# A change to a kernel

A Trainium2 kernel in raw Bass. Each change is traced through the code before it is run; then its result is given, and at the end why.

## The inputs

From the reference program:

~~~python
kernel_name = 'mk_flamingo_gated_d2_seqx_r8_337f64'
~~~

The reference program's inputs, by name, type and shape:

~~~text
x: float32 [16, 64, 512]
ctx_4096: float32 [16, 64, 512]
mask_BxSxS2_ff0: float32 [16, 64, 64]
g_xattn: float32 [2]
g_ffn: float32 [2]
L0_xattn_Wq: float32 [64, 64]
L0_xattn_bq: float32 [64]
L0_xattn_Wk: float32 [64, 64]
L0_xattn_bk: float32 [64]
L0_xattn_Wv: float32 [64, 64]
L0_xattn_bv: float32 [64]
L0_ffn_weight: float32 [512, 512]
L0_ffn_bias: float32 [512]
L0_ffn_centroids: float32 [64, 512]
L0_ffn_assignments: int32 [512]
L1_xattn_wq: float32 [512, 4096]
L1_xattn_wk: float32 [512, 1024]
L1_xattn_wv: float32 [512, 1024]
L1_xattn_wo: float32 [4096, 512]
L1_ffn_w_gate: float32 [256, 512]
L1_ffn_s_wgate: float32 [256]
L1_ffn_w_up: float32 [256, 512]
L1_ffn_s_wup: float32 [256]
L1_ffn_w_down: float32 [512, 256]
L1_ffn_s_wdown: float32 [512]
L1_ffn_inv_gate: float32 [512]
L1_ffn_inv_up: float32 [512]
L1_ffn_inv_inter: float32 [256]
~~~

## The kernel

This version passes the check below. Parts that the changes do not touch are left out, as marked.

~~~python
from contextlib import ExitStack
import numpy as np
import concourse.bass as bass
from concourse import mybir
F32 = mybir.dt.float32
F32R = mybir.dt.float32r
BF16 = mybir.dt.bfloat16
I32 = mybir.dt.int32
ALU = mybir.AluOpType
ACT = mybir.ActivationFunctionType
AX = mybir.AxisListType
P = 128
B, S, D = 16, 64, 512
TOKENS = B * S
TILES = TOKENS // P
# ... lines 16 to 21 stand in the diff
GH = HEADS // KV_HEADS
INNER = 256
# ... lines 24 to 26 left out
def row_sums(nc, dve, c, t, s_sum, s_mv, n):
    nc.vector.bn_stats(c["bn6"][:, t, :], c["x_sb"][:, t, :]).then_inc(s_sum, 1)
    dve.wait_ge(s_sum, n + 1)
    nc.vector.bn_aggr(c["mv"][:, t, :], c["bn6"][:, t, :]).then_inc(s_mv, 1)
def variance_eps(nc, c, s_var):
    nc.vector.tensor_scalar(c["veps"][:, :], c["mv"][:, :, 1], LN_EPS, None, ALU.add).then_inc(s_var, 1)
def inverse_deviation(nc, pool, c, s_var, s_rstd):
    pool.wait_ge(s_var, 1)
    nc.gpsimd.tensor_tensor(c["rstd"][:, :, 0], c["veps"][:, :], c["mhalf"][:, :], ALU.pow)\
      .then_inc(s_rstd, 1)
# ... lines 37 to 42 stand in the diff
        def bank(name):
            return ctx.enter_context(nc.psum_tensor(name, [P, 512], F32))
        def sem(name):
            return ctx.enter_context(nc.semaphore(name))
# ... lines 47 to 52 left out
        xn = sb("xn0", [P, D])
# ... lines 54 to 66 left out
        TP = [bank("TP0"), bank("TP1")]
        OB = bank("OB")
        s_x = [sem(f"x{t}_loaded") for t in range(TILES)]
        s_wq, s_wv, s_par, s_ctx = sem("w_qk_loaded"), sem("w_v_loaded"), sem("params_loaded"), sem("ctx_loaded")
        s_zero = sem("weights_zeroed")
        s_tg = sem("gates_ready")
        s_sum, s_mv, s_var, s_rstd = sem("sums_ready"), sem("mean_var_ready"), sem("var_ready"), sem("rstd_ready")
        s_wqk, s_chi, s_clo = sem("w_qk_split"), sem("ctx_hi_ready"), sem("ctx_lo_ready")
        s_xn = sem("xn_ready")
        s_qk, qk_hi, qk_free = sem("qk_done"), sem("qk_hi_ready"), sem("qk_free")
        s_v, s_vsb = sem("v_done"), sem("v_ready")
        s_r = sem("r_done")
# ... lines 79 to 84 stand in the diff
        VALUE = 6
        block = ctx.enter_context(nc.Block())
        @block.sync
        def _(sp):
            ctx_b = d["ctx"].rearrange("(t b p) n -> t p b n", b=2, p=S)
            def load_ctx(t):
                for h in range(2):
                    sp.dma_start(ctx_two[S * h:S * h + S, :, :], ctx_b[t, :, :, :]).then_inc(s_ctx, 16)
            load_ctx(0)
            for t in range(TILES):
                sp.dma_start(x_sb[:, t, :], d["x"][P * t:P * t + P, :]).then_inc(s_x[t], 16)
# ... lines 96 to 104 left out
        def _(act):
# ... lines 106 to 124 left out
            def tile(t, behind, ahead):
                for u in range(8):
                    act.wait_ge(s_max, 8 * t + u + 1)
                    nc.scalar.activation(prob[:, u % 4, :], RR[u % 3][:, :], ACT.Exp,
                                         bias=nmax[:, u:u + 1], accum_out=zsum[:, u:u + 1])\
# ... lines 130 to 137 left out
                    if u in CTX_SPLIT and ahead:
                        ctx_round(t + 1, CTX_SPLIT.index(u))
                    if u == PROJECT_A and ahead:
# ... lines 141 to 152 stand in the diff
            with act.Fori(1, TILES - 1) as t:
                tile(t, True, True)
# ... lines 155 to 160 stand in the diff
            nc.vector.memset(c["mhalf"][:, :], -0.5).then_inc(s_zero, 1)
            def normalize(t):
                nc.vector.tensor_scalar(xn[:, :], x_sb[:, t, :], mv[:, t, 0:1], rstd[:, t, :],
                                        ALU.subtract, ALU.mult).then_inc(s_xn, 1)
            def qk_rest(t, n):
                dve.wait_ge(qk_hi, 4 * t + n + 1)
                b, is_k = n // 2, n % 2
                if is_k:
                    nc.vector.scalar_tensor_tensor(out=k_lo[:, b, :], in0=QK[1][:, :],
                                                   scalar=b_qk[:, 1:2], in1=k_hi[:, b, :],
                                                   op0=ALU.add, op1=ALU.subtract).then_inc(qk_free, 1)
# ... lines 172 to 175 left out
            def value(t):
                dve.wait_ge(s_v, t + 1)
                nc.vector.tensor_tensor(v_sb[:, :, :], OB[:, :].rearrange("p (j c) -> p j c", j=KC),
                                        bv[:, :, :].rearrange("p b c -> p (b c)").unsqueeze(1)
                                        .broadcast_to([P, KC, P]), ALU.add).then_inc(s_vsb, 1)
# ... lines 181 to 235 left out
            dve.wait_ge(s_mv, TILES)
# ... lines 237 to 242 left out
            with dve.Fori(1, TILES - 1) as t:
                tile(t, True, True)
# ... lines 245 to 255 stand in the diff
                pool.wait_ge(s_chi, 2 * t + b + 1)
                nc.gpsimd.tensor_tensor(ctx_stk[S:P, b, :], ctx_two[S:P, b, :], ctx_stk[S:P, b, :],
                                        ALU.subtract).then_inc(s_clo, 1)
            def tile(t, ahead):
                for u in range(8):
# ... lines 261 to 263 left out
                    nc.gpsimd.tensor_tensor(prob[:, u % 4, :], prob[:, u % 4, :],
                                            rz[:, u:u + 1].broadcast_to([P, D]), ALU.mult).then_inc(s_p, 1)
# ... lines 266 to 271 stand in the diff
            pool.wait_ge(s_zero, 2)
            inverse_deviation(nc, pool, c, s_var, s_rstd)
# ... lines 274 to 279 stand in the diff
                b, w = n // 2, n % 2
                pe.wait_ge(s_clo, 2 * t + b + 1)
                if not first:
# ... lines 283 to 286 left out
            def values(t, first):
                pe.wait_ge(s_xn, t + 1)
                if not first:
                    pe.wait_ge(s_upd, t)
                for j in range(KC):
                    mm = nc.tensor.matmul(OB[:, j * P:(j + 1) * P], xn[:, j * P:(j + 1) * P], w_v[:, :],
# ... lines 293 to 305 left out
            def transposes(t, u, behind):
                pe.wait_ge(s_p, 8 * t + u + 1)
                if u >= 2 or behind:
                    pe.wait_ge(pt_act if u % 2 else pt_dve, 4 * t + u // 2)
                for j in range(KC):
                    mm = nc.tensor.transpose(TP[u % 2][:, j * P:(j + 1) * P],
                                             prob[:, u % 4, j * P:(j + 1) * P], ident[:, :])
                mm.then_inc(s_t, 1)
# ... lines 314 to 351 left out
                transposes(TILES - 1, u, True)
            outputs(TILES - 1)
# ... lines 354 to 361 stand in the diff
        def sb(name, shape, dt=F32):
            return ctx.enter_context(nc.sbuf_tensor(name, shape, dt))
        def bank(name):
# ... lines 365 to 374 stand in the diff
        dense = sb("dense", [P, TILES, D])
        nmax = sb("nmax1", [P, 2])
# ... lines 377 to 380 left out
        hits = sb("hits", [P, 2, CLUSTERS])
        hit_sum = sb("hit_sum", [P, CLUSTERS])
# ... lines 383 to 391 stand in the diff
        TP = [bank("TP0_"), bank("TP1_")]
# ... lines 393 to 402 stand in the diff
                                             sem("rz_ready"), sem("hits_ready"))
# ... lines 404 to 423 stand in the diff
                                     ACT.Copy).then_inc(s_hi, 1)
            def softmax(t, p):
                act.wait_ge(s_maxt, t + 1)
                act.wait_ge(s_dense, 2 * t + 1)
                nc.scalar.activation(e_cl[:, p, :], DA[p][:, 0:CLUSTERS], ACT.Exp,
                                     bias=nmax_t[:, p:p + 1], scale=INV_TEMPERATURE,
# ... lines 430 to 437 left out
                softmax(TILES - 2 + p, p)
        @block.vector
# ... lines 440 to 456 stand in the diff
            def split(t, p):
                dve.wait_ge(s_hi, t + 1)
                nc.vector.tensor_tensor(xt_lo[:, p, :, :], TP[p][:, :].rearrange("p (k t) -> p k t", k=KC),
                                        xt_hi[:, p, :, :], ALU.subtract).then_inc(s_lo, 1)
            def softmax_and_bias(t, p):
# ... lines 462 to 471 left out
            def hit(t, p):
# ... lines 473 to 484 left out
                nc.vector.tensor_tensor(row_gate[:, t, :], row_hit[:, p:p + 1], tg[:, 2:3], ALU.mult)\
                  .then_inc(s_gate, 1)
            for p in range(2):
# ... lines 488 to 500 stand in the diff
            dve.wait_ge(s_cnt, 1)
            nc.vector.tensor_scalar(selected[:, :], CNT[0:CLUSTERS, 0:P], 0.0, None, ALU.is_gt)\
# ... lines 503 to 506 left out
            for t in range(TILES):
                nc.vector.scalar_tensor_tensor(out=dense[:, t, :], in0=dense[:, t, :],
                                               scalar=row_gate[:, t, :], in1=ROW[:, :],
                                               op0=ALU.mult, op1=ALU.mult).then_inc(s_gated, 1)
                if t >= 2:
                    dve.wait_ge(s_upd, t - 1)
                    row_sums(nc, dve, c, t - 2, s_sum_, s_mv, t - 2)
            for t in range(TILES - 2, TILES):
# ... lines 515 to 537 stand in the diff
                pe.wait_ge(s_xn, t + 1)
                for k in range(KC):
                    mm = nc.tensor.transpose(TP[p][:, k * P:(k + 1) * P], xn[:, p, k * P:(k + 1) * P],
                                             ident[:, :])
                mm.then_inc(s_t, 1)
            def products(t, p):
                pe.wait_ge(s_lo, t + 1)
                for k in range(KC):
                    for n, (x, w) in enumerate(((xt_lo, w_hi), (xt_hi, w_lo), (xt_hi, w_hi))):
                        first, last = k == 0 and n == 0, k == KC - 1 and n == 2
                        nc.tensor.matmul(DA[p][:, 0:HALF], x[:, p, k, :], w[:, k, 0:HALF],
                                         start=first, stop=last)
                        mm = nc.tensor.matmul(DB[p][:, 0:HALF], x[:, p, k, :], w[:, k, HALF:W],
                                              start=first, stop=last)
# ... lines 552 to 558 stand in the diff
            with pe.Fori(1, TILES // 2 - 1) as i:
                for p in range(2):
# ... lines 561 to 569 left out
            nc.tensor.matmul(CNT[0:CLUSTERS, 0:P], hit_sum[:, :], ones[:, :], start=True, stop=True)\
              .then_inc(s_cnt, 1)
            pe.wait_ge(s_sel, 1)
# ... lines 573 to 629 stand in the diff
        ("o", 0, 12), ("o", 1, 13), ("o", 2, 14), ("o", 3, 15)]
PIECES = len(OWN) + len(NEXT)
RING = 4
# ... lines 633 to 636 left out
def piece_own(gp, kind, n):
    return PIECES * gp + len(NEXT) + [p[:2] for p in OWN].index((kind, n)) + 1
def piece_first(gp, kind, n):
# ... lines 640 to 648 stand in the diff
        def bank(name):
            return ctx.enter_context(nc.psum_tensor(name, [P, 512], F32))
        def sem(name):
# ... lines 652 to 659 stand in the diff
        wo = [sb(f"wo_{h}", [P, 2, GH, D], F32R) for h in ("hi", "lo")]
        v_stk = sb("v_stk", [P, B, 2 * DH], F32R)
        k_rot = sb("k_rot", [P, TOKENS])
# ... lines 663 to 670 stand in the diff
        nmax = sb("nmax2", [P, 4])
        zsum = sb("zsum2", [P, 4])
        rz = sb("rz2", [P, 4])
        pt_hi = sb("pt_hi", [P, 512], F32R)
        pt_lo = sb("pt_lo", [P, 512], F32R)
        ot_hi = sb("ot_hi", [P, GH, P], F32R)
# ... lines 677 to 684 stand in the diff
        s_masked, s_max, s_exp, s_rz, s_p = (sem("masked_ready"), sem("max_ready"), sem("exp_done"),
                                             sem("rz_ready"), sem("p_ready"))
# ... lines 687 to 718 stand in the diff
                if ahead:
                    for r, (kind, n, _) in enumerate(NEXT):
                        stream(gp + 1, PIECES * gp, PIECES + r, 2 * gp + 2, kind, n)
# ... lines 722 to 724 left out
        def raw_piece(place, kind):
            src = raw[:, place % RING, :]
# ... lines 727 to 737 left out
        def _(pool):
            def split(base, place, parity, kind, n):
                hi, lo = target(parity, kind, n)
                pool.wait_ge(s_hi, base + place + 1)
                nc.gpsimd.tensor_tensor(lo, raw_piece(place, kind), hi, ALU.subtract).then_inc(s_piece, 1)
# ... lines 743 to 770 left out
            with pool.Fori(0, PAIRS - 1) as gp:
                pair(gp, True)
            pair(PAIRS - 1, False)
# ... lines 774 to 780 stand in the diff
                    nc.scalar.activation(e_sb[:, r, :], masked[:, r, :], ACT.Exp, bias=nmax[:, r:r + 1],
                                         accum_out=zsum[:, r:r + 1]).then_inc(s_exp, 1)
            def round_pt(N):
                act.wait_ge(s_t, N + 1)
                nc.scalar.activation(pt_hi[:, :], TB[:, :], ACT.Copy).then_inc(s_pthi, 1)
            def round_ot(N):
                act.wait_ge(s_pv, N + 1)
                nc.scalar.activation(ot_hi[:, :, :].rearrange("p h (b q) -> p b h q", b=2),
                                     PB[:, :].rearrange("p (b h q) -> p b h q", b=2, h=GH),
                                     ACT.Copy).then_inc(s_othi, 1)
            def round_v(gp, tile):
                act.wait_ge(s_v, 8 * gp + tile + 1)
                for b in range(2):
                    rows = slice(S * b, S * b + S)
                    nc.scalar.activation(v_stk[rows, 2 * tile + b, :], VB[rows, 0:2 * DH], ACT.Copy)\
                      .then_inc(s_vhi, 1)
            def round_piece(base, place, parity, kind, n):
                slot = place % RING
# ... lines 799 to 808 stand in the diff
                    if n >= 1:
# ... lines 810 to 827 left out
            with act.Fori(0, PAIRS - 1) as gp:
                pair(gp, True)
# ... lines 830 to 836 stand in the diff
                v = src[:, :].rearrange("p (b s) -> p b s", s=S)
                a = rope_a[:, :].rearrange("p (b s) -> p b s", s=S)
                b = rope_b[:, :].rearrange("p (b s) -> p b s", s=S)
                if not first:
                    dve.wait_ge(s_rot, job)
                nc.vector.tensor_tensor(a, v, cos.broadcast_to([P, 8, S]), ALU.mult).then_inc(s_parts, 1)
                for h in range(2):
                    rows, other = slice(S * h, S * h + S), slice(S * (1 - h), S * (1 - h) + S)
                    nc.vector.tensor_tensor(b[other], v[rows], sin[rows].broadcast_to([S, 8, S]), ALU.mult)\
                      .then_inc(s_parts, 1)
            def rope_q(job, M, h, first=False):
                dve.wait_ge(s_q, M + 1)
                rope_parts(job, QB[h % 2], 0, first)
            def rope_k(job, K):
                dve.wait_ge(s_k, K + 1)
                rope_parts(job, KB, 1)
            def rest_v(gp, tile):
                dve.wait_ge(s_vhi, 2 * (8 * gp + tile) + 2)
                for b in range(2):
                    rows, other = slice(S * b, S * b + S), slice(S * (1 - b), S * (1 - b) + S)
                    nc.vector.tensor_tensor(v_stk[other, 2 * tile + b, :], VB[rows, 0:2 * DH],
                                            v_stk[rows, 2 * tile + b, :], ALU.subtract).then_inc(s_vlo, 1)
# ... lines 859 to 867 left out
            def normalize(N, n):
                dve.wait_ge(s_exp, 4 * N + 4)
                nc.vector.reciprocal(rz[:, :], zsum[:, :]).then_inc(s_rz, 1)
                dve.wait_ge(s_rz, N + 1)
                if n:
                    dve.wait_ge(s_t, N)
                nc.vector.tensor_tensor(p_dup[:, :, :, :], e_sb[:, :, :].unsqueeze(2).broadcast_to([P, 4, 2, S]),
                                        rz[:, :].unsqueeze(2).unsqueeze(3).broadcast_to([P, 4, 2, S]),
                                        ALU.mult).then_inc(s_p, 1)
            def rest_pt(N):
                dve.wait_ge(s_pthi, N + 1)
                nc.vector.tensor_tensor(pt_lo[:, :], TB[:, :], pt_hi[:, :], ALU.subtract).then_inc(s_ptlo, 1)
            def rest_ot(N):
                dve.wait_ge(s_othi, N + 1)
                nc.vector.tensor_tensor(ot_lo[:, :, :].rearrange("p h (b q) -> p b h q", b=2),
                                        PB[:, :].rearrange("p (b h q) -> p b h q", b=2, h=GH),
                                        ot_hi[:, :, :].rearrange("p h (b q) -> p b h q", b=2),
                                        ALU.subtract).then_inc(s_otlo, 1)
            def accumulate(N, tile):
                dve.wait_ge(s_o, N + 1)
# ... lines 888 to 899 stand in the diff
            def pair(gp, ahead):
                for n in range(SLOTS):
                    N = SLOTS * gp + n
# ... lines 903 to 920 left out
                N = SLOTS * gp + SLOTS
# ... lines 922 to 935 left out
        def _(pe):
# ... lines 937 to 940 left out
            def query(out, half, h):
                cols = slice(512 * half, 512 * half + 512)
                for k in range(KC):
                    mm = three(out, [w[:, h, k, :] for w in wq], [x[:, k, cols] for x in (xt_hi, xt_lo)],
                               k == 0, k == KC - 1)
                mm.then_inc(s_q, 1)
            def key(half):
                cols = slice(512 * half, 512 * half + 512)
                for k in range(KC):
                    mm = three(KB[:, :], [w[:, k, :] for w in wk], [x[:, k, cols] for x in (ctx_hi, ctx_lo)],
                               k == 0, k == KC - 1)
                mm.then_inc(s_k, 1)
            def value(tile):
                cols = slice(P * tile, P * tile + P)
                for k in range(KC):
# ... lines 956 to 974 stand in the diff
                    pe.wait_ge(s_ptlo, N)
                for r in range(4):
                    mm = nc.tensor.transpose(TB[:, r * P:(r + 1) * P],
                                             p_dup[:, r, :, :].rearrange("p a k -> p (a k)"), ident[:, :])
                mm.then_inc(s_t, 1)
            def outputs(gp, N, n):
# ... lines 981 to 988 left out
                for h in range(GH):
                    mm = three(OB[:, :], [o[:, h, :] for o in (ot_hi, ot_lo)], [w[:, g, h, :] for w in wo],
# ... lines 991 to 1019 left out
            def pair(gp, ahead):
                for n in range(SLOTS):
                    N = SLOTS * gp + n
# ... lines 1023 to 1037 left out
                    if n in K_SLOTS and (n != 13 or ahead):
                        K = K_SLOTS.index(n) + 1
# ... lines 1040 to 1053 left out
                N = SLOTS * gp + SLOTS
# ... lines 1055 to 1061 left out
def quantised_swiglu(nc, d, c, out):
    x_sb, ident, tg = c["x_sb"], c["ident"], c["tg"]
    mv, rstd = c["mv"], c["rstd"]
    IC = INNER // P
    SMOOTH, QUANTISE, GATE_UP, INTER, DOWN = STAGES = range(5)
    with ExitStack() as ctx:
        def sb(name, shape, dt=F32):
            return ctx.enter_context(nc.sbuf_tensor(name, shape, dt))
        def bank(name):
            return ctx.enter_context(nc.psum_tensor(name, [P, 512], F32))
        def sem(name):
            return ctx.enter_context(nc.semaphore(name))
# ... lines 1074 to 1101 left out
        TQ = [bank("TG"), bank("TU")]
        GU = [bank("GU0"), bank("GU1")]
        TI, DN = bank("TI"), bank("DN")
        s_wgu, s_wd, s_small = sem("wgu_loaded"), sem("wd_loaded"), sem("small_loaded")
        s_whi, s_wlo = sem("w_hi_ready"), sem("w_lo_ready")
# ... lines 1107 to 1109 left out
        s_qm, s_clip, s_t, s_qt, s_mm = (sem("quantised"), sem("clipped"), sem("t_done"), sem("q_t_ready"),
                                         sem("gate_up_done"))
# ... lines 1112 to 1118 left out
        block = ctx.enter_context(nc.Block())
# ... lines 1120 to 1129 left out
        def _(sp):
            sp.dma_start(inv_gu[:, 1, :], d["inv_up"].partition_broadcast(P)).then_inc(s_inv, 16)
            for n, name in enumerate(("w_gateT", "w_upT")):
                sp.dma_start(wgu_raw[:, n, :, :], d[name].rearrange("(k p) n -> p k n", p=P)).then_inc(s_wgu, 16)
            sp.dma_start(wd_raw[:, :, :], d["w_downT"].rearrange("(k p) n -> p k n", p=P)).then_inc(s_wd, 16)
            out_t = out.rearrange("(t p) n -> t p n", p=P)
            with sp.Fori(0, TILES) as t:
                sp.wait_ge(s_x, t + 1)
                sp.dma_start(out_t[t, :, :], x_sb[:, t, :]).then_inc(s_out, 16)
            sp.wait_ge(s_out, 16 * TILES)
# ... lines 1140 to 1211 left out
            def normalize(t):
                nc.vector.tensor_scalar(xb[:, :], x_sb[:, t, :], mv[:, t, 0:1], rstd[:, t, :],
                                        ALU.subtract, ALU.mult).then_inc(s_xb, 1)
# ... lines 1215 to 1286 left out
        def _(pe):
            def transposes(t, p, first):
                pe.wait_ge(s_clip, t + 1)
                if not first:
                    pe.wait_ge(s_qt, 2 * t)
                for n in range(2):
                    for k in range(KC):
                        mm = nc.tensor.transpose(TQ[n][:, k * P:(k + 1) * P], qm[:, p, n, k * P:(k + 1) * P],
                                                 ident[:, :])
                mm.then_inc(s_t, 1)
# ... lines 1297 to 1311 left out
            def down(t):
                pe.wait_ge(s_wlo, 2)
                pe.wait_ge(s_qit, t + 1)
                for k in range(IC):
                    for h in (1, 0):
                        mm = nc.tensor.matmul(DN[:, :], qi_t[:, k, :], wd[h][:, k, :],
# ... lines 1318 to 1329 left out
def rope_tables(scale):
    inv = (1.0 / 10000.0 ** (np.arange(0, DH, 2, dtype=np.float32) / np.float32(DH))).astype(np.float32)
    ang = (np.arange(S, dtype=np.float32)[:, None] * inv[None, :]).astype(np.float32).T
# ... lines 1333 to 1338 stand in the diff
            return ctx.enter_context(nc.sbuf_tensor(name, shape, dt))
        c = {
            "x_sb": sb("x_sb", [P, TILES, D]),
            "ident": sb("ident", [P, P]),
            "tg": sb("tg", [P, 4]),
            "mv": sb("mv", [P, TILES, 2]),
            "veps": sb("veps", [P, TILES]),
            "rstd": sb("rstd", [P, TILES, 1]),
            "bn6": sb("bn6", [P, TILES, 6]),
            "mhalf": sb("mhalf", [P, TILES]),
# ... lines 1349 to 1358 stand in the diff
            quantised_swiglu(nc, d, c, out)
        else:
            with nc.semaphore("st") as st, nc.Block() as block:
                @block.sync
                def _(sp):
                    sp.dma_start(out.rearrange("(t p) n -> p t n", p=P), c["x_sb"][:, :, :]).then_inc(st, 16)
                    sp.wait_ge(st, 16)
# ... lines 1366 to 1406 left out
~~~

## The check

Each version is built for the chip and then run in the instruction-level simulator with its race detector on. The run must end, and the outputs must be finite and agree with the reference within bounds. A version can fail by a data race, a semaphore race, a deadlock, NaN or inf, wrong values, a read of memory that it has not written, or a refusal by the build. The simulator fills memory that was never written with NaN and refuses most reads of bytes that still belong to an earlier tile. The race detector takes semaphore waits and drains, with what follows from them, as order. Queue order serves between TensorE's matmuls and transposes, except in the row-tile case below; on another engine it does not order a compute instruction's write after an earlier compute instruction's read, whatever the distance. It also counts as data races, when nothing orders them, two engines on one PSUM bank and 32-partition quadrant, reads included; two matmuls from different row tiles of one tiling mode into one bank and quadrant; and two Pool instructions in which different Q7 cores both read or both write the same 16 partitions, the cores being counted from each operand's start partition. A wait on an engine's compute instruction covers its earlier compute instructions. Most reads of SBUF or PSUM bytes last written under another tensor's name are refused, padding included.

## Change 1, to the kernel above

~~~diff
--- before.py
+++ after.py
@@ -16,6 +16,7 @@
 KC = D // P
 LN_EPS = 1e-5
 CLUSTERS = 64
+W = CLUSTERS + D
 THRESHOLD = 0.01
 INV_TEMPERATURE = 10.0
 HEADS, KV_HEADS, DH = 32, 8, 128
@@ -37,6 +38,10 @@
 def channel_attention(nc, d, c):
     x_sb, ident, tg = c["x_sb"], c["ident"], c["tg"]
     mv, rstd = c["mv"], c["rstd"]
+    eighths = [c[n][:, :, :].rearrange("p k (h n) -> p (k h) n", h=TILES // KC)
+               for n in ("ctx_raw", "ctx_hi", "ctx_lo")]
+    ctx_raw, ctx_hi, ctx_lo = eighths
+    w_raw, w_hi, w_lo = c["w_raw"], c["w_hi"], c["w_lo"]
     with ExitStack() as ctx:
         def sb(name, shape, dt=F32):
             return ctx.enter_context(nc.sbuf_tensor(name, shape, dt))
@@ -79,6 +84,9 @@
         s_max, s_exp, s_rz, s_p = sem("max_ready"), sem("exp_done"), sem("rz_ready"), sem("prob_ready")
         s_t, pt_act, pt_dve = sem("t_done"), sem("pt_by_act"), sem("pt_by_dve")
         s_o, s_upd = sem("o_done"), sem("x_updated")
+        s_raw, s_thi, s_tlo = sem("ctxT_loaded"), sem("ctxT_hi_ready"), sem("ctxT_lo_ready")
+        s_w, s_whi, s_wlo = sem("w_loaded"), sem("w_hi_ready"), sem("w_lo_ready")
+        s_var2, s_rstd2 = sem("new_var_ready"), sem("new_rstd_ready")
         PROJECT_A, PROJECT_B = 4, 2
         CTX_SPLIT = (1, 5)
         UPDATE = 4
@@ -141,12 +149,19 @@
                         qk_round(t + 1, 0)
                     if u == PROJECT_A + 1 and ahead:
                         qk_round(t + 1, 1)
+                act.wait_ge(s_raw, 16)
+                nc.scalar.activation(ctx_hi[:, t, :], ctx_raw[:, t, :], ACT.Copy).then_inc(s_thi, 1)
             ctx_round(0, 0)
             act.wait_ge(s_wq, 32)
             nc.scalar.activation(w_qk_hi[:, :, :], w_qk[:, :, :], ACT.Copy).then_inc(s_wqk, 1)
             ctx_round(0, 1)
             qk_round(0, 0)
             qk_round(0, 1)
+            act.dma_start(c["ctx_raw"][:, :, :], d["ctxT"].rearrange("(k p) n -> p k n", p=P)).then_inc(s_raw, 16)
+            act.dma_start(w_raw[:, :, :], d["w_cl"].rearrange("(k p) n -> p k n", p=P)).then_inc(s_w, 16)
+            act.dma_start(c["bias0"][:, :], d["bias0"].partition_broadcast(P)).then_inc(c["s_small"], 16)
+            act.dma_start(c["assign_i"][:, :], d["assign"].partition_broadcast(CLUSTERS)).then_inc(c["s_small"], 16)
+            act.dma_start(c["cluster_id"][:, :], d["cluster_ids"]).then_inc(c["s_small"], 16)
             act.wait_ge(s_tg, 16)
             nc.scalar.activation(tg[:, :], tg[:, :], ACT.Tanh).then_inc(s_tg, 1)
             tile(0, False, True)
@@ -155,6 +170,8 @@
             tile(TILES - 1, True, False)
             for u in (5, 7):
                 evacuate(TILES - 1, u)
+            act.wait_ge(s_w, 16)
+            nc.scalar.activation(w_hi[:, :, :], w_raw[:, :, :], ACT.Copy).then_inc(s_whi, 1)
         @block.vector
         def _(dve):
             nc.vector.memset(w_v[:, :], 0.0).then_inc(s_zero, 1)
@@ -245,11 +262,16 @@
             tile(TILES - 1, True, False)
             inverse(TILES - 1, 7)
             evacuate(TILES - 1, 6)
+            dve.wait_ge(s_whi, 1)
+            nc.vector.tensor_tensor(w_lo[:, :, :], w_raw[:, :, :], w_hi[:, :, :], ALU.subtract)\
+              .then_inc(s_wlo, 1)
             update(TILES - 1)
             new_rows(TILES - 1)
             dve.wait_ge(s_sum, 2 * TILES)
             for t in range(TILES):
                 nc.vector.bn_aggr(mv[:, t, :], c["bn6"][:, t, :]).then_inc(s_mv, 1)
+            dve.wait_ge(s_mv, 2 * TILES)
+            variance_eps(nc, c, s_var2)
         @block.gpsimd
         def _(pool):
             def ctx_rest(t, b):
@@ -266,6 +288,9 @@
                     if u in CTX_SPLIT and ahead:
                         pool.wait_ge(s_p, 8 * t + u + 1)
                         ctx_rest(t + 1, CTX_SPLIT.index(u))
+                pool.wait_ge(s_thi, t + 1)
+                nc.gpsimd.tensor_tensor(ctx_lo[:, t, :], ctx_raw[:, t, :], ctx_hi[:, t, :],
+                                        ALU.subtract).then_inc(s_tlo, 1)
             ctx_rest(0, 0)
             ctx_rest(0, 1)
             pool.wait_ge(s_clo, 2)
@@ -274,6 +299,7 @@
             with pool.Fori(0, TILES - 1) as t:
                 tile(t, True)
             tile(TILES - 1, False)
+            inverse_deviation(nc, pool, c, s_var2, s_rstd2)
         @block.tensor
         def _(pe):
             def project(t, n, first=False):
@@ -354,8 +380,8 @@
 def clustered_linear(nc, d, c):
     x_sb, ident, tg = c["x_sb"], c["ident"], c["tg"]
     mv, rstd = c["mv"], c["rstd"]
-    ctx_hi, ctx_lo, ctx_raw = c["ctx_hi"], c["ctx_lo"], c["ctx_raw"]
-    W = CLUSTERS + D
+    w_hi, w_lo, bias, assign_i, cluster_id, s_small = (c[n] for n in ("w_hi", "w_lo", "bias0", "assign_i",
+                                                                      "cluster_id", "s_small"))
     HALF = W // 2
     DENSE_A = HALF - CLUSTERS
     with ExitStack() as ctx:
@@ -365,10 +391,6 @@
             return ctx.enter_context(nc.psum_tensor(name, [P, 512], F32))
         def sem(name):
             return ctx.enter_context(nc.semaphore(name))
-        w_raw = sb("w_raw", [P, KC, W])
-        w_hi = sb("w_hi", [P, KC, W], F32R)
-        w_lo = sb("w_lo", [P, KC, W], F32R)
-        bias = sb("bias0", [P, D])
         xn = sb("xn1", [P, 2, D])
         xt_hi = sb("xt_hi", [P, 2, KC, P], F32R)
         xt_lo = sb("xt_lo", [P, 2, KC, P], F32R)
@@ -383,9 +405,7 @@
         ones = sb("ones", [P, P])
         row_hit = sb("row_hit", [P, 2])
         row_gate = sb("row_gate", [P, TILES, 1])
-        assign_i = sb("assign_i", [CLUSTERS, D], I32)
         assign_f = sb("assign_f", [CLUSTERS, D])
-        cluster_id = sb("cluster_id", [CLUSTERS, 1])
         one_hot = sb("one_hot", [CLUSTERS, D])
         selected = sb("selected", [CLUSTERS, P])
         gated = sb("gated", [P, 2, D])
@@ -393,10 +413,6 @@
         DA = [bank("DA0"), bank("DA1")]
         DB = [bank("DB0"), bank("DB1")]
         CNT, ROW = bank("CNT"), bank("ROW")
-        s_w, s_small, s_raw = sem("w_loaded"), sem("small_loaded"), sem("ctxT_loaded")
-        s_whi, s_wlo = sem("w_hi_ready"), sem("w_lo_ready")
-        s_ctx = sem("ctx_split")
-        s_var, s_rstd = sem("var_ready"), sem("rstd_ready")
         s_xn, s_t, s_hi, s_lo = sem("xn_ready"), sem("t_done"), sem("xt_hi_ready"), sem("xt_lo_ready")
         s_mm, s_dense = sem("dense_done"), sem("dense_ready")
         s_max, s_maxt, s_exp, s_rz, s_hit = (sem("max_ready"), sem("max_scaled"), sem("exp_done"),
@@ -404,20 +420,15 @@
         s_row, s_gate, s_sum = sem("row_hit_ready"), sem("row_gate_ready"), sem("hit_sum_steps")
         s_const, s_af, s_oh = sem("consts_ready"), sem("assign_f_ready"), sem("one_hot_ready")
         s_cnt, s_sel, s_rowsel = sem("count_done"), sem("selected_ready"), sem("rowsel_done")
-        s_gated, s_upd, s_var2 = sem("gated_ready"), sem("x_updated"), sem("new_var_ready")
+        s_gated, s_upd = sem("gated_ready"), sem("x_updated")
         s_sum_, s_mv = sem("sums_ready"), sem("mean_var_ready")
+        s_var, s_rstd = sem("var_ready"), sem("rstd_ready")
         block = ctx.enter_context(nc.Block())
         @block.sync
         def _(sp):
-            sp.dma_start(w_raw[:, :, :], d["w_cl"].rearrange("(k p) n -> p k n", p=P)).then_inc(s_w, 16)
-            sp.dma_start(bias[:, :], d["bias0"].partition_broadcast(P)).then_inc(s_small, 16)
-            sp.dma_start(assign_i[:, :], d["assign"].partition_broadcast(CLUSTERS)).then_inc(s_small, 16)
-            sp.dma_start(cluster_id[:, :], d["cluster_ids"]).then_inc(s_small, 16)
-            sp.dma_start(ctx_raw[:, :, :], d["ctxT"].rearrange("(k p) n -> p k n", p=P)).then_inc(s_raw, 16)
+            load_ahead(sp, d, c)
         @block.scalar
         def _(act):
-            act.wait_ge(s_w, 16)
-            nc.scalar.activation(w_hi[:, :, :], w_raw[:, :, :], ACT.Copy).then_inc(s_whi, 1)
             def split(t, p):
                 act.wait_ge(s_t, t + 1)
                 nc.scalar.activation(xt_hi[:, p, :, :], TP[p][:, :].rearrange("p (k t) -> p k t", k=KC),
@@ -440,17 +451,6 @@
         def _(dve):
             nc.vector.memset(ones[:, :], 1.0).then_inc(s_const, 1)
             nc.vector.memset(hit_sum[:, :], 0.0).then_inc(s_const, 1)
-            variance_eps(nc, c, s_var)
-            dve.wait_ge(s_whi, 1)
-            nc.vector.tensor_tensor(w_lo[:, :, :], w_raw[:, :, :], w_hi[:, :, :], ALU.subtract)\
-              .then_inc(s_wlo, 1)
-            dve.wait_ge(s_small, 48)
-            nc.vector.tensor_copy(assign_f[:, :], assign_i[:, :]).then_inc(s_af, 1)
-            dve.wait_ge(s_af, 1)
-            nc.vector.tensor_scalar(one_hot[:, :], assign_f[:, :], cluster_id[:, 0:1], None,
-                                    ALU.is_equal).then_inc(s_oh, 1)
-            dve.wait_ge(s_rstd, 1)
-            dve.wait_ge(s_const, 2)
             def normalize(t, p):
                 nc.vector.tensor_scalar(xn[:, p, :], x_sb[:, t, :], mv[:, t, 0:1], rstd[:, t, :],
                                         ALU.subtract, ALU.mult).then_inc(s_xn, 1)
@@ -488,13 +488,25 @@
                 normalize(p, p)
             for p in range(2):
                 split(p, p)
-            with dve.Fori(0, TILES // 2 - 1) as i:
+            dve.wait_ge(s_small, 48)
+            nc.vector.tensor_copy(assign_f[:, :], assign_i[:, :]).then_inc(s_af, 1)
+            dve.wait_ge(s_af, 1)
+            nc.vector.tensor_scalar(one_hot[:, :], assign_f[:, :], cluster_id[:, 0:1], None,
+                                    ALU.is_equal).then_inc(s_oh, 1)
+            dve.wait_ge(s_const, 2)
+            for p in range(2):
+                normalize(p + 2, p)
+            def tile(t, p, ahead):
+                softmax_and_bias(t, p)
+                split(t + 2, p)
+                if ahead:
+                    normalize(t + 4, p)
+                hit(t, p)
+            with dve.Fori(0, TILES // 2 - 2) as i:
                 for p in range(2):
-                    normalize(2 * i + p + 2, p)
-                for p in range(2):
-                    softmax_and_bias(2 * i + p, p)
-                    split(2 * i + p + 2, p)
-                    hit(2 * i + p, p)
+                    tile(2 * i + p, p, True)
+            for p in range(2):
+                tile(TILES - 4 + p, p, False)
             for p in range(2):
                 softmax_and_bias(TILES - 2 + p, p)
                 hit(TILES - 2 + p, p)
@@ -515,23 +527,14 @@
                 dve.wait_ge(s_upd, t + 1)
                 row_sums(nc, dve, c, t, s_sum_, s_mv, t)
             dve.wait_ge(s_mv, TILES)
-            variance_eps(nc, c, s_var2)
+            variance_eps(nc, c, s_var)
         @block.gpsimd
         def _(pool):
-            inverse_deviation(nc, pool, c, s_var, s_rstd)
-            pool.wait_ge(s_raw, 16)
-            for k in range(KC):
-                nc.gpsimd.tensor_copy(ctx_hi[:, k, :], ctx_raw[:, k, :]).then_inc(s_ctx, 1)
-                pool.wait_ge(s_ctx, 2 * k + 1)
-                nc.gpsimd.tensor_tensor(ctx_lo[:, k, :], ctx_raw[:, k, :], ctx_hi[:, k, :], ALU.subtract)\
-                  .then_inc(s_ctx, 1)
             for t in range(TILES):
                 pool.wait_ge(s_gated, t + 1)
                 nc.gpsimd.tensor_tensor(x_sb[:, t, :], x_sb[:, t, :], dense[:, t, :], ALU.add)\
                   .then_inc(s_upd, 1)
-            pool.wait_ge(s_var2, 1)
-            nc.gpsimd.tensor_tensor(rstd[:, :, 0], c["veps"][:, :], c["mhalf"][:, :], ALU.pow)\
-              .then_inc(s_rstd, 1)
+            inverse_deviation(nc, pool, c, s_var, s_rstd)
         @block.tensor
         def _(pe):
             def transposes(t, p):
@@ -552,7 +555,6 @@
                 mm.then_inc(s_mm, 1)
             transposes(0, 0)
             transposes(1, 1)
-            pe.wait_ge(s_wlo, 1)
             for p in range(2):
                 products(p, p)
                 transposes(p + 2, p)
@@ -573,57 +575,6 @@
             pe.wait_ge(s_oh, 1)
             nc.tensor.matmul(ROW[:, :], selected[:, :], one_hot[:, :], start=True, stop=True)\
               .then_inc(s_rowsel, 1)
-def transpose_normalized(nc, c, xt_hi, xt_lo):
-    x_sb, ident = c["x_sb"], c["ident"]
-    mv, rstd = c["mv"], c["rstd"]
-    with ExitStack() as ctx:
-        xn = ctx.enter_context(nc.sbuf_tensor("xn2", [P, 2, D], F32))
-        TP = [ctx.enter_context(nc.psum_tensor(f"TPx{p}", [P, 512], F32)) for p in range(2)]
-        def sem(name):
-            return ctx.enter_context(nc.semaphore(name))
-        s_xn, s_t, s_hi, s_lo = sem("xn_ready"), sem("t_done"), sem("xt_hi_ready"), sem("xt_lo_ready")
-        block = ctx.enter_context(nc.Block())
-        def columns(t):
-            return bass.ts(t, P)
-        @block.vector
-        def _(dve):
-            def normalize(t, p):
-                nc.vector.tensor_scalar(xn[:, p, :], x_sb[:, t, :], mv[:, t, 0:1], rstd[:, t, :],
-                                        ALU.subtract, ALU.mult).then_inc(s_xn, 1)
-            for p in range(2):
-                normalize(p, p)
-            def rest(t, p):
-                dve.wait_ge(s_hi, t + 1)
-                nc.vector.tensor_tensor(xt_lo[:, :, columns(t)], TP[p][:, :].rearrange("p (k t) -> p k t", k=KC),
-                                        xt_hi[:, :, columns(t)], ALU.subtract).then_inc(s_lo, 1)
-            with dve.Fori(0, TILES // 2 - 1) as i:
-                for p in range(2):
-                    rest(2 * i + p, p)
-                    normalize(2 * i + p + 2, p)
-            for p in range(2):
-                rest(TILES - 2 + p, p)
-        @block.scalar
-        def _(act):
-            with act.Fori(0, TILES // 2) as i:
-                for p in range(2):
-                    act.wait_ge(s_t, 2 * i + p + 1)
-                    nc.scalar.activation(xt_hi[:, :, columns(2 * i + p)],
-                                         TP[p][:, :].rearrange("p (k t) -> p k t", k=KC),
-                                         ACT.Copy).then_inc(s_hi, 1)
-        @block.tensor
-        def _(pe):
-            def transposes(t, p):
-                pe.wait_ge(s_xn, t + 1)
-                for k in range(KC):
-                    mm = nc.tensor.transpose(TP[p][:, k * P:(k + 1) * P], xn[:, p, k * P:(k + 1) * P],
-                                             ident[:, :])
-                mm.then_inc(s_t, 1)
-            for p in range(2):
-                transposes(p, p)
-            with pe.Fori(1, TILES // 2) as i:
-                for p in range(2):
-                    pe.wait_ge(s_lo, 2 * i + p - 1)
-                    transposes(2 * i + p, p)
 OWN = [("q", 0, 0), ("q", 1, 1), ("q", 2, 2), ("k", 0, 2), ("q", 3, 3),
        ("o", 0, 4), ("o", 1, 5), ("o", 2, 6), ("o", 3, 6)]
 NEXT = [("v", 0, 7), ("v", 1, 7), ("q", 0, 8), ("q", 1, 9), ("q", 2, 10), ("k", 0, 10), ("q", 3, 11),
@@ -640,9 +591,33 @@
     return PIECES * gp + [p[:2] for p in NEXT].index((kind, n)) + 1
 def q_job(gp, n):
     return JOBS * gp + 5 + n + sum(s < n for s in K_SLOTS) - (n <= K_SLOTS[-1] - SLOTS)
+def weight_views(d):
+    return {"q": d["wq"].rearrange("(k p) (g h n) -> g h p k n", p=P, h=GH, n=DH),
+            "k": d["wk"].rearrange("(k p) (g n) -> g p k n", p=P, n=DH),
+            "v": d["wv"].rearrange("(k p) (g n) -> g p k n", p=P, n=2 * DH),
+            "o": d["wo"].rearrange("(g h p) n -> g h p n", p=P, h=GH)}
+def load_piece(sp, c, views, gp, g, slot, kind, n):
+    if kind == "o":
+        dst, src = c["raw"][:, slot, :], views["o"][g, n]
+    elif kind == "v":
+        dst = c["raw"][:, slot, :].rearrange("p (k n) -> p k n", n=2 * DH)
+        src = views["v"][gp, :, 2 * n:2 * n + 2, :]
+    else:
+        dst = c["raw"][:, slot, :].rearrange("p (k n) -> p k n", n=DH)
+        src = views["q"][g, n] if kind == "q" else views["k"][g]
+    sp.dma_start(dst, src).then_inc(c["s_raw"][slot], 16)
+def load_ahead(sp, d, c):
+    views = weight_views(d)
+    for place, (kind, n, _) in enumerate(NEXT[:RING]):
+        load_piece(sp, c, views, 0, 0, place, kind, n)
+    for h in range(2):
+        sp.dma_start(c["mask"][S * h:S * h + S, :, :], d["mask"]).then_inc(c["s_tab"], 16)
+    sp.dma_start(c["rope"][:, :, :], d["rope"]).then_inc(c["s_tab"], 16)
 def grouped_attention(nc, d, c):
     x_sb, ident, tg = c["x_sb"], c["ident"], c["tg"]
+    mv, rstd = c["mv"], c["rstd"]
     ctx_hi, ctx_lo = c["ctx_hi"], c["ctx_lo"]
+    raw, mask, rope, s_raw, s_tab = (c[n] for n in ("raw", "mask", "rope", "s_raw", "s_tab"))
     with ExitStack() as ctx:
         def sb(name, shape, dt=F32):
             return ctx.enter_context(nc.sbuf_tensor(name, shape, dt))
@@ -652,8 +627,6 @@
             return ctx.enter_context(nc.semaphore(name))
         xt_hi = sb("xT_hi", [P, KC, TOKENS], F32R)
         xt_lo = sb("xT_lo", [P, KC, TOKENS], F32R)
-        transpose_normalized(nc, c, xt_hi, xt_lo)
-        raw = sb("raw", [P, RING, 512])
         wq = [sb(f"wq_{h}", [P, GH, KC, P], F32R) for h in ("hi", "lo")]
         wk = [sb(f"wk_{h}", [P, KC, P], F32R) for h in ("hi", "lo")]
         wv = [sb(f"wv_{h}", [P, KC, 2 * DH], F32R) for h in ("hi", "lo")]
@@ -663,8 +636,6 @@
         q_rot = sb("q_rot", [P, 2, 8, GH, S])
         rope_a = sb("rope_a", [P, 512])
         rope_b = sb("rope_b", [P, 512])
-        rope = sb("rope", [P, 4, S])
-        mask = sb("mask", [P, B, S])
         masked = sb("masked", [P, 4, S])
         e_sb = sb("e_sb", [P, 4, S])
         p_dup = sb("p_dup", [P, 4, 2, S])
@@ -677,8 +648,8 @@
         ot_lo = sb("ot_lo", [P, GH, P], F32R)
         QB = [bank("QB0"), bank("QB1")]
         KB, VB, SB_, TB, PB, OB = (bank(n) for n in ("KB", "VB2", "SB", "TB", "PB", "OB2"))
-        s_tab, s_raw, s_piece = sem("tables_loaded"), [sem(f"raw{r}_loaded") for r in range(RING)], sem("pieces_split")
-        s_hi = sem("piece_hi_ready")
+        s_hi, s_piece = sem("piece_hi_ready"), sem("pieces_split")
+        s_xn, s_xt, s_xhi, s_xlo = sem("xn_ready"), sem("xn_transposed"), sem("xt_hi_ready"), sem("xt_lo_ready")
         s_q, s_k, s_v = sem("q_done"), sem("k_done"), sem("v_done")
         s_s, s_t, s_pv, s_o = sem("scores_done"), sem("t_done"), sem("pv_done"), sem("o_done")
         s_parts, s_rot = sem("rope_parts_ready"), sem("rotated")
@@ -687,32 +658,22 @@
         s_pthi, s_ptlo, s_othi, s_otlo = sem("pt_hi_ready"), sem("pt_lo_ready"), sem("ot_hi_ready"), sem("ot_lo_ready")
         s_vhi, s_vlo, s_acc = sem("v_hi_ready"), sem("v_lo_ready"), sem("x_accumulated")
         s_sum, s_mv, s_var, s_rstd = sem("sums_ready"), sem("mean_var_ready"), sem("var_ready"), sem("rstd_ready")
-        wq_d = d["wq"].rearrange("(k p) (g h n) -> g h p k n", p=P, h=GH, n=DH)
-        wk_d = d["wk"].rearrange("(k p) (g n) -> g p k n", p=P, n=DH)
-        wv_d = d["wv"].rearrange("(k p) (g n) -> g p k n", p=P, n=2 * DH)
-        wo_d = d["wo"].rearrange("(g h p) n -> g h p n", p=P, h=GH)
+        xn = q_rot[:, 1, :, :, :].rearrange("p (t b) h s -> p t (b h s)", t=4)
+        TX = [SB_, TB]
+        views = weight_views(d)
         block = ctx.enter_context(nc.Block())
-        def source(gp, g, kind, n):
-            return {"q": lambda: wq_d[g, n], "k": lambda: wk_d[g], "o": lambda: wo_d[g, n],
-                    "v": lambda: wv_d[gp, :, 2 * n:2 * n + 2, :]}[kind]()
         def target(parity, kind, n):
             return {"q": lambda: [w[:, n, :, :] for w in wq], "k": lambda: [w[:, :, :] for w in wk],
                     "o": lambda: [w[:, parity, n, :] for w in wo],
                     "v": lambda: [w[:, 2 * n:2 * n + 2, :] for w in wv]}[kind]()
         @block.sync
         def _(sp):
-            for h in range(2):
-                sp.dma_start(mask[S * h:S * h + S, :, :], d["mask"]).then_inc(s_tab, 16)
             def stream(gp, base, place, g, kind, n):
-                slot = place % RING
+                sp.wait_ge(s_piece, base + place - RING + 1)
+                load_piece(sp, c, views, gp, g, place % RING, kind, n)
+            for place, (kind, n, _) in enumerate(NEXT):
                 if place >= RING:
-                    sp.wait_ge(s_piece, base + place - RING + 1)
-                w = source(gp, g, kind, n)
-                wide = 2 * DH if kind == "v" else DH
-                dst = raw[:, slot, :] if kind == "o" else raw[:, slot, :].rearrange("p (k n) -> p k n", n=wide)
-                sp.dma_start(dst, w).then_inc(s_raw[slot], 16)
-            for place, (kind, n, _) in enumerate(NEXT):
-                stream(0, 0, place, 0, kind, n)
+                    stream(0, 0, place, 0, kind, n)
             def pair(gp, ahead):
                 for r, (kind, n, _) in enumerate(OWN):
                     stream(gp, PIECES * gp, len(NEXT) + r, 2 * gp + 1, kind, n)
@@ -774,7 +735,6 @@
             inverse_deviation(nc, pool, c, s_var, s_rstd)
         @block.scalar
         def _(act):
-            act.dma_start(rope[:, :, :], d["rope"]).then_inc(s_tab, 16)
             def exps(N):
                 act.wait_ge(s_max, N + 1)
                 for r in range(4):
@@ -799,10 +759,22 @@
                 act.wait_ge(s_raw[slot], (16 // RING) * (base + place - slot) + 16)
                 nc.scalar.activation(target(parity, kind, n)[0], raw_piece(place, kind), ACT.Copy)\
                   .then_inc(s_hi, 1)
-            for place, (kind, n, _) in enumerate(NEXT):
-                round_piece(0, place, 0, kind, n)
-                if 2 <= place < 6:
-                    round_v(0, place - 2)
+            def round_x(t):
+                act.wait_ge(s_xt, t + 1)
+                nc.scalar.activation(xt_hi[:, :, P * t:P * t + P],
+                                     TX[t % 2][:, :].rearrange("p (k t) -> p k t", k=KC),
+                                     ACT.Copy).then_inc(s_xhi, 1)
+            def first_pieces(a, b):
+                for place in range(a, b):
+                    round_piece(0, place, 0, *NEXT[place][:2])
+            first_pieces(0, 2)
+            for t in range(TILES):
+                round_x(t)
+                if t % 2:
+                    round_v(0, t // 2)
+                if t < 5:
+                    first_pieces(t + 2, t + 3)
+            first_pieces(7, len(NEXT))
             def pair(gp, ahead):
                 for n in range(SLOTS):
                     N = SLOTS * gp + n
@@ -830,7 +802,6 @@
             pair(PAIRS - 1, False)
         @block.vector
         def _(dve):
-            dve.wait_ge(s_tab, 48)
             def rope_parts(job, src, is_k, first=False):
                 cos = rope[:, 2 * is_k, :].unsqueeze(1)
                 sin = rope[:, 2 * is_k + 1, :].unsqueeze(1)
@@ -888,12 +859,29 @@
                 nc.vector.scalar_tensor_tensor(out=x_sb[:, tile, :], in0=OB[:, :], scalar=tg[:, 1:2],
                                                in1=x_sb[:, tile, :], op0=ALU.mult, op1=ALU.add)\
                   .then_inc(s_acc, 1)
-            for tile in range(4):
-                rest_v(0, tile)
-            for h in range(GH):
-                rope_q(q_job(0, h - GH), h, h, first=(h == 0))
-                if h == 1:
-                    rope_k(q_job(0, h - GH) + 1, 0)
+            def normalize_x(t):
+                nc.vector.tensor_scalar(xn[:, t % 4, :], x_sb[:, t, :], mv[:, t, 0:1], rstd[:, t, :],
+                                        ALU.subtract, ALU.mult).then_inc(s_xn, 1)
+            def rest_x(t):
+                dve.wait_ge(s_xhi, t + 1)
+                nc.vector.tensor_tensor(xt_lo[:, :, P * t:P * t + P],
+                                        TX[t % 2][:, :].rearrange("p (k t) -> p k t", k=KC),
+                                        xt_hi[:, :, P * t:P * t + P], ALU.subtract).then_inc(s_xlo, 1)
+            for t in range(4):
+                normalize_x(t)
+            for t in range(TILES):
+                rest_x(t)
+                if t < 4:
+                    normalize_x(t + 4)
+                if t % 2:
+                    rest_v(0, t // 2)
+                if t == 3:
+                    dve.wait_ge(s_tab, 48)
+                if t >= 4:
+                    h = t - 4
+                    rope_q(q_job(0, h - GH), h, h, first=(h == 0))
+                    if h == 1:
+                        rope_k(q_job(0, h - GH) + 1, 0)
             def final_rows(tile):
                 dve.wait_ge(s_acc, SLOTS * PAIRS - TILES + tile + 1)
                 row_sums(nc, dve, c, tile, s_sum, s_mv, tile)
@@ -956,19 +944,34 @@
                     mm = three(VB[:, 0:2 * DH], [x[:, k, cols] for x in (ctx_hi, ctx_lo)],
                                [w[:, k, :] for w in wv], k == 0, k == KC - 1)
                 mm.then_inc(s_v, 1)
-            pe.wait_ge(s_piece, piece_first(0, "v", 1))
-            for tile in range(4):
-                if tile:
-                    pe.wait_ge(s_vlo, 2 * tile)
-                value(tile)
-            for h in range(GH):
-                pe.wait_ge(s_piece, piece_first(0, "q", h))
-                if h >= 2:
-                    pe.wait_ge(s_parts, 3 * q_job(0, h - 2 - GH) + 3)
-                query(QB[h % 2][:, :], 0, h)
-                if h == 1:
-                    pe.wait_ge(s_piece, piece_first(0, "k", 0))
-                    key(0)
+            def transpose_x(t):
+                pe.wait_ge(s_xn, t + 1)
+                if t >= 2:
+                    pe.wait_ge(s_xlo, t - 1)
+                for k in range(KC):
+                    mm = nc.tensor.transpose(TX[t % 2][:, k * P:(k + 1) * P], xn[:, t % 4, k * P:(k + 1) * P],
+                                             ident[:, :])
+                mm.then_inc(s_xt, 1)
+            for t in range(TILES):
+                transpose_x(t)
+                if t == 1:
+                    pe.wait_ge(s_piece, piece_first(0, "v", 1))
+                if t % 2:
+                    if t > 1:
+                        pe.wait_ge(s_vlo, 2 * (t // 2))
+                    value(t // 2)
+                if t >= 4:
+                    h = t - 4
+                    if h == 0:
+                        pe.wait_ge(s_xlo, 4)
+                    pe.wait_ge(s_piece, piece_first(0, "q", h))
+                    if h >= 2:
+                        pe.wait_ge(s_parts, 3 * q_job(0, h - 2 - GH) + 3)
+                    query(QB[h % 2][:, :], 0, h)
+                    if h == 1:
+                        pe.wait_ge(s_piece, piece_first(0, "k", 0))
+                        key(0)
+            pe.wait_ge(s_xlo, TILES)
             def transposes(N, n):
                 pe.wait_ge(s_p, N + 1)
                 if n:
@@ -1333,6 +1336,23 @@
     cos, sin = np.cos(ang), np.sin(ang)
     return (np.concatenate([cos, cos]) * scale).astype(np.float32), \
            (np.concatenate([sin, -sin]) * scale).astype(np.float32)
+def layer_0(nc, d, c, upto):
+    with ExitStack() as ctx:
+        def sb(name, shape, dt=F32):
+            return ctx.enter_context(nc.sbuf_tensor(name, shape, dt))
+        both = c | {
+            "ctx_raw": sb("ctx_raw", [P, KC, TOKENS]),
+            "w_raw": sb("w_raw", [P, KC, W]),
+            "w_hi": sb("w_hi", [P, KC, W], F32R),
+            "w_lo": sb("w_lo", [P, KC, W], F32R),
+            "bias0": sb("bias0", [P, D]),
+            "assign_i": sb("assign_i", [CLUSTERS, D], I32),
+            "cluster_id": sb("cluster_id", [CLUSTERS, 1]),
+            "s_small": ctx.enter_context(nc.semaphore("linear_small_loaded")),
+        }
+        channel_attention(nc, d, both)
+        if upto >= 2:
+            clustered_linear(nc, d, both)
 def program(nc, d, out, upto=4):
     with ExitStack() as ctx:
         def sb(name, shape, dt=F32):
@@ -1349,10 +1369,14 @@
             "ctx_hi": sb("ctx_hi", [P, KC, TOKENS], F32R),
             "ctx_lo": sb("ctx_lo", [P, KC, TOKENS], F32R),
         }
-        channel_attention(nc, d, c)
-        if upto >= 2:
-            with nc.sbuf_tensor("ctx_raw", [P, KC, TOKENS], F32) as ctx_raw:
-                clustered_linear(nc, d, c | {"ctx_raw": ctx_raw})
+        c |= {
+            "raw": sb("raw", [P, RING, 512]),
+            "mask": sb("mask", [P, B, S]),
+            "rope": sb("rope", [P, 4, S]),
+            "s_raw": [ctx.enter_context(nc.semaphore(f"raw{r}_loaded")) for r in range(RING)],
+            "s_tab": ctx.enter_context(nc.semaphore("tables_loaded")),
+        }
+        layer_0(nc, d, c, upto)
         if upto >= 3:
             grouped_attention(nc, d, c)
         if upto >= 4:
~~~

### Trace

1. Hunks in order.
- W becomes a module constant.
- Channel attention: `eighths` views, w_raw/w_hi/w_lo from c, and semaphores s_raw, s_thi, s_tlo, s_w, s_whi, s_wlo, s_var2, s_rstd2.
- Its ACT: a ctx_hi eighth per tile, five DMAs, w_hi at the end. DVE: w_lo, second variance. Pool: a ctx_lo eighth per tile, second rstd.
- Clustered linear: preparations removed, `load_ahead` on SP, DVE loop reordered, PE wait on s_wlo removed, Pool context split removed.
- `transpose_normalized` removed; its work goes into grouped attention, with xn in q_rot half 1 and banks SB_, TB.
- raw, mask, rope, their semaphores and `layer_0` buffers hoisted.

2. Eighths. TILES = 8, KC = 4, h = 2: [P,4,1024] becomes [P,8,512], and strides 1024 and 512 merge. ACT does t = 0..7, each after `act.wait_ge(s_raw, 16)`. ctx_raw has one writer, the ACT DMA, with 16 as its full count. Pool's ctx_lo waits `s_thi, t + 1`, so trip 0 wants 1, trip 3 wants 4, the last wants 8. That wait also covers ctx_raw through ACT's own wait. Copy into F32R on ACT and a subtract on Pool are legal, and all operands are SBUF.

3. Can Pool's wait at the end of tile t stop ACT inside tile t? ACT needs Pool's prob products and ctx_rest(t+1). Both are issued in Pool's u loop, ahead of that wait. ACT's `qk_round(t + 1, ...)` depends on s_clo from u = 1, again inside the loop. No printed ACT wait of tile t needs Pool's tile t+1. No cycle.

4. Channel tail. ACT waits s_w, writes w_hi and raises s_whi; DVE waits s_whi 1 and writes w_lo, with w_raw covered transitively. DVE stands before update(7) here; ACT's last evacuations, u = 5 and 7, need transposes, whose bank waits are on evacuations already issued. ACT therefore arrives. s_mv counts 8 from row_sums and 8 from the final bn_aggr, so `s_mv, 2 * TILES` is all sixteen. variance_eps overwrites veps, which Pool's first pow read; DVE's wait on s_rstd before normalize lies in left-out lines. The second pow writes rstd after s_var2, and a wait on DVE's instruction covers its earlier normalizes.

5. Removed waits: s_rstd, s_wlo and s_whi in clustered linear. Their producers now sit in the preceding Block. Is a Block end an order? The passing grouped attention has PE read ctx_hi and ctx_lo, written by Pool in clustered linear, with s_ctx awaited by no later block; likewise mv crosses bare from channel attention to clustered linear. The detector accepted those across Block ends, and the new crossings are of the same kind. The three s_small DMAs may still fly at the boundary, but DVE waits 48, all three, before reading assign_i and before softmax_and_bias. s_small belongs to layer_0, so it outlives the first function.

6. Clustered DVE loop. s_xn order is 0,1,2,3, then t+4. normalize(p+2,p) rewrites xn[p] after split(p), which waited s_hi, hence s_t: transposes(p) has read it. In tile(t), split(t+2) waits s_hi t+3, hence transposes(t+2,p) is done; then normalize(t+4,p) may write. Fori(0,2) gives t = 0..3, normalizing 4..7; then tiles 4 and 5 split 6 and 7; then softmax 6 and 7. PE transposes(t+2) wants s_xn t+3: for t = 0, 3 of the 4 already issued. softmax_and_bias(t) still precedes split(t+2), so the DA/DB banks keep their order before products(t+2). `s_const, 2` precedes every hit.

7. load_ahead. raw slots 0..3 get places 0..3, each on its own semaphore, so ACT's threshold of 16 holds; places 4 up go through `stream` with wait s_piece place-3. s_tab gets 16 × 3 = 48. These buffers are program-level, so nothing overlays them.

8. Grouped prologue, data. q_rot[:,1] is [P,8,4,64], viewed as 4 × 512 columns. normalize_x(t+4) overwrites slot t%4 after rest_x(t), which waited s_xhi t+1, hence s_xt t+1. TX banks: transpose_x(t) waits s_xlo t-1, the DVE read of t-2, itself after ACT's read. So ACT and DVE read one bank in turn, and PE writes after both. SB_ and TB pass to scores and probability transposes after `pe.wait_ge(s_xlo, TILES)`. Prologue queries are half 0; q_rot's rotations are in left-out lines, and a half-1 query comes after PE's last transpose.

9. Grouped prologue, deadlock. PE t = 4: transpose needs s_xlo 3, query 0 needs s_xlo 4 and piece 3, which ACT rounded at t = 0. PE t = 5: value(2) wants s_vlo 4; query 1 piece 4; key piece 6, rounded at t = 3. PE t = 6: query 2 wants the parts of job 0, computed by DVE at t = 4 with first=True, so without s_rot. PE t = 7: transpose wants s_xlo 6, value(3) wants s_vlo 6, both done by DVE before rope_q(1).

10. Suppose Pool splits all eleven first pieces before any rotation (its order is left out). Then DVE stops in rope_q(1) on s_rot. ACT still needs from PE only s_xt 8 and s_v 4, both reached in step 9 ahead of query 3, so pieces 7..10 follow, Pool splits them and rotates. That order does not lock either. x_sb: accumulate writes after s_o, which follows PE's wait on s_xn 8, so normalize_x reads are covered.

11. Space. Grouped attention holds the same tensors as before, raw, mask and rope merely hoisted (8192 + 4096 + 1024 bytes). Layer 0 gains about 47 KiB beside roughly 62 KiB of program-level buffers during channel attention; its own buffers are partly unseen, with the printed ones small. All eight PSUM banks remain the same in grouped attention.

12. Weighing. No fault found. The riskiest new access is xn inside q_rot with TX on SB_/TB; `pe.wait_ge(s_xlo, t - 1)` and `dve.wait_ge(s_xhi, t + 1)` close it. The residue is unseen Pool order and the unseen s_rstd wait. Forecast: it passes.

Verdict before the run: it passes the check (chance of passing: 82 in 100).

### Result

The version passed the check.

## Why change 1 passed

A near version deadlocked:

~~~text
DeadlockException: Deadlock detected!
simulate(): machine quiescent with 53 timeline(s) still parked — deadlock:
  core 0 I-1645: parked on SemWait { wait: SyncWait { sync_type: semaphore, id: 178, ant_name: Some("pieces_split"), wait_mode: sem_ge_imm, wait_value: Some(6), wait_reg: None }, receive_overhead_ns: 0 }
  core 0 I-1856: parked on SemWait { wait: SyncWait { sync_type: semaphore, id: 177, ant_name: Some("piece_hi_ready"), wait_mode: sem_ge_imm, wait_value: Some(6), wait_reg: None }, receive_overhead_ns: 35 }
[cut]
~~~

From that version to this one:

~~~diff
--- before.py
+++ after.py
@@ -773,6 +773,7 @@
                 if t % 2:
                     round_v(0, t // 2)
-                first_pieces(2 + (t + 1) // 2, 2 + (t + 2) // 2)
-            first_pieces(6, len(NEXT))
+                if t < 5:
+                    first_pieces(t + 2, t + 3)
+            first_pieces(7, len(NEXT))
             def pair(gp, ahead):
                 for n in range(SLOTS):
~~~

The easiest place to break is the new prologue of grouped attention. ACT rounds weight pieces between x tiles there, while PE mixes transposes with products that need those pieces.

In `NEXT`, `("k", 0, 10)` has index 5, so at t = 5 PE's `pe.wait_ge(s_piece, piece_first(0, "k", 0))` wants 6. PE reaches `transpose_x(6)` only after that wait and `key(0)`. Place 5 must therefore be rounded before ACT's `round_x(6)`, which waits for `s_xt` 7. The line `first_pieces(t + 2, t + 3)` rounds place 5 at t = 3, after `round_x(3)`, so Pool's split can bring `s_piece` to 6.

The near version's `first_pieces(2 + (t + 1) // 2, 2 + (t + 2) // 2)` rounds places 2, 3, 4 and 5 at t = 0, 2, 4 and 6. Place 5 then follows `round_x(6)`, and this closes a cycle: PE on piece 6, Pool on ACT, ACT on PE.

The message fits. `piece_hi_ready` at 6 is Pool's wait in `split` for place 5. `pieces_split` at 6 is awaited both by `key(0)` and by SP's load of place 9, and the message does not say which of them I-1645 is. The rule comes from the code's own waits; the printed part of the message agrees with it and shows Pool's side of the cycle. The same cycle would hang a chip (not run).

The trace in hindsight. The forecast was right. Step 9 decided it: "key piece 6, rounded at t = 3" is the exact fact the near version lacks, since place 5 there waits for t = 6. Step 10 adds that places 7 to 10 need from PE only `s_xt` 8 and `s_v` 4, and this recounts correctly.



Steps 3, 4, 8, 10 and 11 leaned partly on left-out lines: `qk_round`, the wait on `s_rstd`, the half-1 rotations, Pool's order and the full space sum. The pass settles these for the simulator, along with step 5's reading that a Block's end counts as order.

To carry over. When work from a separate phase is interleaved into a prologue, check for each product that waits on a prepared piece that the preparing engine issues that piece before its own first wait on work that the consuming engine issues after that product.
